# Adaptive-layernorm transformer block with rotary causal attention and top-four expert routing

A Trainium2 kernel in raw Bass, and a series of changes to it. Each change is traced through the code, then its result is given.

The kernel works on 2048 tokens of width 512 in phases: `modulation_and_projection`, `attention`, `route`, `experts` and `combine`. Within a phase every engine has its own instruction stream, and the streams are ordered only by semaphores, raised with `then_inc` and awaited with `wait_ge`. Attention takes the sixteen heads in eight steps of two: the tensor engine writes scores into `s_bank`, the scalar engine takes the exponential, the pool engine masks, and the products gather in `o_bank`. The row maxima of the next pair of heads are computed as items woven into the current step by `timeline`, and `place_max` puts their negatives into rows 96 and 97 of `q_st`, against rows of ones in `k_st`. In `route` the pool engine writes the constants, counted by `s_cst` and `s_cst2`, while the vector engine normalizes and chooses experts, the tensor engine transposes and forms logits, and the scalar engine modulates.

## The inputs

The reference program's inputs, by name, type and shape:

~~~text
L0_attn_x: float32 [1, 2048, 512]
L0_attn_Wqkv_w: float32 [1536, 512]
L0_attn_Wqkv_b: float32 [1536]
L0_ffn_gate_w: float32 [32, 512]
L0_ffn_Wg: float32 [32, 512, 192]
L0_ffn_Wu: float32 [32, 512, 192]
L0_ffn_Wd: float32 [32, 192, 512]
L0_ffn_cWg: float32 [16, 512, 128]
L0_ffn_cWu: float32 [16, 512, 128]
L0_ffn_cWd: float32 [16, 128, 512]
L0_c: float32 [1, 512]
L0_wmod: float32 [512, 3072]
~~~

## The kernel

This version passes the check below. Parts that the changes do not touch are left out, as marked.

~~~python
from contextlib import ExitStack
import numpy as np
import concourse.bass as bass
from concourse import mybir
F32 = mybir.dt.float32
F32R = mybir.dt.float32r
F16 = mybir.dt.float16
I32 = mybir.dt.int32
U32 = mybir.dt.uint32
ALU = mybir.AluOpType
ACT = mybir.ActivationFunctionType
AX = mybir.AxisListType
P = 128
T, D = 2048, 512
H, DH = 16, 32
KT = D // P
TT = T // P
CH = 512
NCH = T // CH
EPS = 1e-5
GROUPS_1, GROUPS_2 = (0, 1, 2), (3, 4, 5)
SWAP = [(i + DH // 2) % DH for i in range(DH)]
# ... lines 23 to 32 left out
def mod_row(nc, out, wmod, silu_cb):
    for k in range(KT):
        last = nc.tensor.matmul(out[:, :], silu_cb[:, k], wmod[:, k], start=(k == 0), stop=(k == KT - 1))
    return last
def gate_floor(nc, dve, out, gate, scratch, step, before):
    n = [before]
    def link(ins):
        n[0] += 1
        ins.then_inc(step, 1)
        dve.wait_ge(step, n[0])
# ... lines 43 to 48 left out
def modulation_and_projection(nc, d, keep):
    with ExitStack() as ctx:
        sb = lambda name, shape, dt=F32: ctx.enter_context(nc.sbuf_tensor(name, shape, dt))
        sem = lambda name: ctx.enter_context(nc.semaphore(name))
        pb = lambda name: ctx.enter_context(nc.psum_tensor(name, [P, CH], F32))
# ... lines 54 to 108 left out
        JOBS = 8
# ... lines 110 to 159 left out
        def _(act):
            act.wait_ge(s_small, 48)
            nc.scalar.activation(silu_c[:, :], c_col[:, :], ACT.Silu).then_inc(s_silu, 1)
            act.wait_ge(s_const, 4)
            def modulate(c, b):
                act.wait_ge(s_mv, c + 1)
                nc.scalar.activation(std[:, :], meanvar[:, :, 1], ACT.Sqrt, bias=eps_col[:, :]).then_inc(s_std, 1)
                for k in range(KT):
                    act.wait_ge(s_tp, c * KT + k + 1)
                    if k == 0:
                        act.wait_ge(s_modc, 2)
                    nc.scalar.activation(h_t[:, b, k], tp[k % 2][:, :], ACT.Identity, bias=mod_col[:, 0, k:k + 1],
                                         scale=mod_col[:, 1, k:k + 1]).then_inc(s_ht, 1)
            def chunk(c, b, last):
                for j in range(JOBS):
                    act.wait_ge(s_pj, c * 12 + j + 1)
                    if j >= 2:
                        act.wait_ge(s_cos, c * JOBS + j - 1)
                        act.wait_ge(s_sw, c * JOBS + j - 1)
                    nc.scalar.activation(biased[:, j % 2], pj[j % 4][:, :], ACT.Identity,
                                         bias=b_qk[:, j:j + 1]).then_inc(s_bi, 1)
                    act.wait_ge(s_rot, c * JOBS + j + 1)
                    if j >= 2:
                        act.wait_ge(s_store[j % 2], (c * (JOBS // 2) + j // 2) * 32)
                    nc.scalar.activation(part_hi[:, j % 2], rotated[:, j % 2], ACT.Copy).then_inc(s_hi, 1)
                if not last:
                    modulate(c + 1, 1 - b)
                for p in range(2):
                    act.wait_ge(s_store[p], (c + 1) * (JOBS * 16))
            modulate(0, 0)
            with act.Fori(0, NCH // 2 - 1) as pair:
                chunk(pair * 2, 0, False)
                chunk(pair * 2 + 1, 1, False)
            chunk(NCH - 2, 0, False)
            chunk(NCH - 1, 1, True)
        @block.vector
        def _(dve):
# ... lines 197 to 212 left out
            def mod_part(i):
                dve.wait_ge(s_mod, i + 1)
                nc.vector.tensor_scalar(mod_col[:, i], pm[i][:, 0:KT], float(i), None,
                                        ALU.add).then_inc(s_modc, 1)
            def chunk(c, last):
                for j in range(JOBS):
                    n = c * JOBS + j
                    wait_apart(dve, s_bi, n + 1, s_x0)
                    if j >= 2:
                        dve.wait_ge(s_rot, n - 1)
                    nc.vector.stream_shuffle(swapped[:, j % 2], biased[:, j % 2], SWAP).then_inc(s_sw, 1)
                    dve.wait_ge(s_sw, n + 1)
                    nc.vector.tensor_tensor(swapped[:, j % 2], swapped[:, j % 2], sin_t[:, bass.ds(c * CH, CH)],
                                            ALU.mult).then_inc(s_sw2, 1)
                    dve.wait_ge(s_sw2, n + 1)
                    dve.wait_ge(s_cos, n + 1)
                    if j >= 2:
                        dve.wait_ge(s_lo, n - 1)
                        dve.wait_ge(s_hi, n - 1)
                    nc.vector.tensor_tensor(rotated[:, j % 2], by_cos[:, j % 2], swapped[:, j % 2],
                                            ALU.add).then_inc(s_rot, 1)
                    dve.wait_ge(s_hi, n + 1)
                    if j >= 2:
                        dve.wait_ge(s_store[j % 2], (c * (JOBS // 2) + j // 2) * 32)
                    nc.vector.tensor_tensor(part_lo[:, j % 2], rotated[:, j % 2], part_hi[:, j % 2],
                                            ALU.subtract).then_inc(s_lo, 1)
                if not last:
                    ln(c + 1, False)
                for t in range(4):
                    dve.wait_ge(s_pj, c * 12 + JOBS + t + 1)
                    nc.vector.tensor_tensor(v_all[:, bass.ds(c * 4 + t, 1), :, 0:DH].rearrange("p o h w -> p (o h) w"),
                                            pj[t % 4][:, :].rearrange("p (h w) -> p h w", w=DH),
                                            b_v[:, :].rearrange("p (h w) -> p h w", w=DH), ALU.add).then_inc(s_v, 1)
            dve.wait_ge(s_x0, 16)
            ln(0, True)
            mod_part(0)
            mod_part(1)
            dve.wait_ge(s_tab, 16 * 8)
            with dve.Fori(0, NCH // 2 - 1) as pair:
                chunk(pair * 2, False)
                chunk(pair * 2 + 1, False)
            chunk(NCH - 2, False)
            chunk(NCH - 1, True)
            dve.wait_ge(s_mod, 3)
            gate_floor(nc, dve, gate_row[:, 0], pm[0][:, :], floor_t, s_flo, 0)
        @block.tensor
        def _(pe):
            def transposes(c):
                pe.wait_ge(s_xn, c * 4 + 4)
                for k in range(KT):
                    if k >= 2:
                        pe.wait_ge(s_ht, c * KT + k - 1)
                    for t in range(4):
                        last = nc.tensor.transpose(tp[k % 2][:, t * P:(t + 1) * P], x_n[:, t, k * P:(k + 1) * P],
                                                   ident[:, :])
                    last.then_inc(s_tp, 1)
            def chunk(c, b, first, last):
                for j in range(JOBS + 4):
                    if j % 4 == 0:
                        pe.wait_ge(s_w[j // 4], 16)
                    if j >= 4:
                        pe.wait_ge(s_bi, c * JOBS + j - 3)
                    elif not first:
                        pe.wait_ge(s_v, c * 4 - 3 + j)
                    for k in range(KT):
                        if j == 0:
                            pe.wait_ge(s_ht, c * KT + k + 1)
                        if j < JOBS:
                            last_mm = nc.tensor.matmul(pj[j % 4][:, :], w_qkv[:, k, j * P:(j + 1) * P], h_t[:, b, k],
                                                       start=(k == 0), stop=(k == KT - 1))
                        else:
                            t = j - JOBS
                            last_mm = nc.tensor.matmul(pj[j % 4][:, :], h_t[:, b, k, t * P:(t + 1) * P],
                                                       w_qkv[:, k, 2 * D:3 * D], start=(k == 0), stop=(k == KT - 1))
                    last_mm.then_inc(s_pj, 1)
                if not last:
                    transposes(c + 1)
            pe.wait_ge(s_silu, 1)
            pe.wait_ge(s_const, 4)
            for g in GROUPS_1[:2]:
                pe.wait_ge(s_wmod[g], 16)
                mod_columns(nc, pm[g], wmod[:, g], silu_c).then_inc(s_mod, 1)
            transposes(0)
            chunk(0, 0, True, False)
            with pe.Fori(0, NCH // 2 - 1) as pair:
                chunk(pair * 2 + 1, 1, False, False)
                chunk(pair * 2 + 2, 0, False, False)
            chunk(NCH - 1, 1, False, True)
            pe.wait_ge(s_sb, 1)
            pe.wait_ge(s_wmod[2], 16)
            mod_row(nc, pm[0], wmod[:, 2], silu_cb).then_inc(s_mod, 1)
PAIRS = H // 2
BLK = 2 * NCH
QK_ROWS = 3 * DH
MASK = -56576.0
def block_pairs():
    return [(h, c, kt) for h in range(2) for c in range(NCH) for kt in range(0, 4 * c + 4, 2)]
def first_query(c, kt):
    return 0 if c == 0 and kt == 1 else max(0, (kt - 4 * c) * P)
def pv_until(k):
    return 40 * (k // NCH) + 2 * (k % NCH + 1) * (k % NCH + 2)
def max_units():
    return [(i, c, CH if c < i // 4 else (i % 4 + 1) * P) for i in range(TT) for c in range(i // 4 + 1)]
SLOTS = block_pairs()
UNITS = max_units()
LAST_OF_CHUNK = [n for n, (i, c, _) in enumerate(UNITS) if i % 4 == 3 and c == i // 4]
N_S = len(SLOTS)
N_BLK = 2 * N_S
KEEP_P = 8
PV_LAG = 2
FOLD_LAG = 4
UNIT_FROM, UNIT_TO = 5, N_S - 3
def max_items():
    out = []
    for n in range(len(UNITS)):
        out.append(("unit", n))
        out += [("rows", cq) for cq, last in enumerate(LAST_OF_CHUNK) if n == last + 3]
    return out + [("rows", NCH - 1)]
ITEMS = max_items()
N_I = len(ITEMS)
ROWS_ITEM = [ITEMS.index(("rows", cq)) for cq in range(NCH)]
# ... lines 334 to 340 left out
def attention(nc, d, keep):
    with ExitStack() as ctx:
        sb = lambda name, shape, dt=F32: ctx.enter_context(nc.sbuf_tensor(name, shape, dt))
        sem = lambda name: ctx.enter_context(nc.semaphore(name))
        pb = lambda name, shape: ctx.enter_context(nc.psum_tensor(name, shape, F32))
# ... lines 346 to 361 left out
        neg_cols = sb("neg_cols", [P, 2, 2, 4])
        neg_rows = sb("neg_rows", [16, 2, P], F32R)
        rden = sb("rden", [P, 4])
        out_h = sb("out_h", [P, 4, DH])
        s_bank = pb("s_bank", [P, 2, CH])
        m_bank = pb("m_bank", [P, 2, 2, CH])
        o_bank = pb("o_bank", [P, 2, CH])
        s_cst = sem("constants_set2")
        s_zero = sem("o_bank_zeroed")
        s_ld = [[sem(f"stack{b}{h}_loaded") for h in range(2)] for b in range(2)]
        s_vh = sem("v_head_copied")
        s_max = sem("max_scores_done")
        s_red = sem("max_reduced")
        s_mq = sem("max_of_chunk_done")
        s_nh = sem("neg_hi_done")
        s_nc = sem("neg_cols_done")
        s_mrow = [sem(f"neg_rows{c}_placed") for c in range(NCH)]
        s_s = sem("scores_done")
        s_exp = sem("exp_done")
# ... lines 381 to 388 left out
        s_wmod = sem("wmod_late_loaded")
        s_mod = sem("mod_done2")
        s_modc = sem("mod_copied2")
        s_flo = sem("gate_floor2")
        block = ctx.enter_context(nc.Block())
        MASKED = [n for n, (h, c, kt) in enumerate(SLOTS) if kt >= 4 * c]
        @block.sync
        def _(sp):
            parts = d["qk_parts"]
            def load(pair, b, h):
                order = [(0, 0), (0, 1), (1, 0)] if h == 0 else [(0, 1), (0, 0), (1, 0)]
                for r, (qp, kp) in enumerate(order):
                    src = bass.ds((pair * 2 + h) * DH, DH)
                    sp.dma_start(q_st[b][h][r * DH:(r + 1) * DH, :].bitcast(F32), parts[qp, 0, src, :]).then_inc(s_ld[b][h], 16)
                    sp.dma_start(k_st[b][h][r * DH:(r + 1) * DH, :].bitcast(F32), parts[kp, 1, src, :]).then_inc(s_ld[b][h], 16)
            def place_max(pair, b, cq):
                sp.wait_ge(s_red, pair * N_I + ROWS_ITEM[cq] + 1)
                for h in range(2):
                    for part in range(2):
                        r = h * 8 + part * 4
                        sp.dma_start(q_st[b][h][QK_ROWS + part:QK_ROWS + part + 1, cq * CH:(cq + 1) * CH].bitcast(F32),
                                     neg_rows[r:r + 4, cq % 2, :].bitcast(F32)).then_inc(s_mrow[cq], 16)
            def step(it, s, more):
                st = 2 * it + s
                place_max(st + 1, 1 - s, 0)
                place_max(st + 1, 1 - s, 1)
                if more:
                    sp.wait_ge(s_s, st * N_BLK + N_BLK // 2)
                    load(st + 2, s, 0)
                place_max(st + 1, 1 - s, 2)
                place_max(st + 1, 1 - s, 3)
                if more:
                    sp.wait_ge(s_s, st * N_BLK + N_BLK)
                    load(st + 2, s, 1)
            for b in range(2):
                for h in range(2):
                    load(b, b, h)
            for i, g in enumerate(GROUPS_2):
                sp.dma_start(wmod[:, i], d["wmod"].rearrange("(k p) (g n) -> g p k n", p=P, n=D)[g]).then_inc(s_wmod, 16)
            for cq in range(NCH):
                place_max(0, 0, cq)
            with sp.Fori(0, PAIRS // 2 - 1) as it:
                for s in range(2):
                    step(it, s, True)
            step(PAIRS // 2 - 1, 0, False)
            for c in range(NCH):
                sp.wait_ge(s_mrow[c], PAIRS * 64)
        @block.gpsimd
        def _(pool):
            def copy_v(head, h):
                nc.gpsimd.tensor_copy(v_h[h][:, :, :], v_all[:, :, bass.ds(head, 1), :].rearrange("p t o w -> p t (o w)")
                                      ).then_inc(s_vh, 1)
            nc.gpsimd.memset(ident16[:, :], 0.0).then_inc(s_cst, 1)
            nc.gpsimd.memset(mask16[:, :], 0.0).then_inc(s_cst, 1)
            nc.gpsimd.memset(fold[:, :], 0.0).then_inc(s_cst, 1)
            pool.wait_ge(s_cst, 3)
            nc.gpsimd.affine_select(out=ident16[:, :], in_=ident16[:, :], compare_op=ALU.not_equal, fill=1.0,
                                    base=0, pattern=[[-1, P]], channel_multiplier=1).then_inc(s_cst, 1)
            nc.gpsimd.affine_select(out=mask16[:, :], in_=mask16[:, :], compare_op=ALU.is_ge, fill=MASK,
                                    base=0, pattern=[[-1, P]], channel_multiplier=1).then_inc(s_cst, 1)
            nc.gpsimd.affine_select(out=fold[:, :], in_=fold[:, :], compare_op=ALU.not_equal, fill=1.0,
                                    base=0, pattern=[[-1, DH + 1]], channel_multiplier=1).then_inc(s_cst, 1)
            pool.wait_ge(s_cst, 6)
            nc.gpsimd.affine_select(out=fold[:, :], in_=fold[:, :], compare_op=ALU.not_equal, fill=1.0,
                                    base=-P // 2, pattern=[[-1, DH + 1]], channel_multiplier=1).then_inc(s_cst, 1)
            pool.wait_ge(s_cst, 7)
            for h in range(2):
                copy_v(h, h)
            def step(st, first, last):
                for n in MASKED:
                    h, c, kt = SLOTS[n]
                    for j in range(2):
                        blk = 2 * n + j
                        wait_apart(pool, s_exp, st * N_BLK + blk + 1, s_cst)
                        q0 = first_query(c, kt + j)
                        w = (kt + j - 4 * c) * P + P - q0
                        tile = probs[:, blk % KEEP_P, q0:q0 + w]
                        nc.gpsimd.affine_select(out=tile, in_=tile, compare_op=ALU.is_ge, fill=0.0,
                                                base=P - w, pattern=[[1, w]], channel_multiplier=-1).then_inc(s_mask, 1)
                    if c == 0 and kt == 2:
                        if h == 0 and not first:
                            wait_apart(pool, s_pv, st * N_BLK, s_cst)
                            copy_v(2 * st + 1, 1)
                        if h == 1 and not last:
                            wait_apart(pool, s_pv, st * N_BLK + N_BLK // 2, s_cst)
                            copy_v(2 * st + 2, 0)
            step(0, True, False)
# ... lines 476 to 480 left out
        def _(act):
            def copy_o(st, k, first):
                act.wait_ge(s_pv, st * N_BLK + pv_until(k))
                if not (first and k < 2):
                    act.wait_ge(s_comb, 8 * st + k - 1)
                nc.scalar.activation(o_t[:, k % 2], o_bank[:, k % 2], ACT.Copy).then_inc(s_oe, 1)
            def step(st, first, last):
                for n in range(N_S):
                    h, c, kt = SLOTS[n]
                    for j in range(2):
                        blk = 2 * n + j
                        act.wait_ge(s_s, st * N_BLK + blk + 1)
                        if not (first and blk < KEEP_P):
                            act.wait_ge(s_pv, st * N_BLK + blk - KEEP_P + 1)
                        q0 = first_query(c, kt + j)
                        nc.scalar.activation(probs[:, blk % KEEP_P, q0:], s_bank[:, blk % 2, q0:], ACT.Exp,
                                             scale=DH ** -0.5).then_inc(s_exp, 1)
                    if n >= PV_LAG and ended_chunk(n - PV_LAG) is not None:
                        copy_o(st, ended_chunk(n - PV_LAG), first)
                    if n == PV_LAG - 1 and not first:
                        copy_o(st - 1, 2 * NCH - 1, False)
                if last:
                    copy_o(st, 2 * NCH - 1, first)
            act.wait_ge(s_zero, 1)
            step(0, True, False)
            with act.Fori(0, PAIRS // 2 - 1) as it:
                for s in range(2):
                    step(2 * it + 1 + s, False, False)
            step(PAIRS - 1, False, True)
        @block.vector
        def _(dve):
            def reduce_unit(pair, y, u):
                i, c, w = UNITS[u]
                dve.wait_ge(s_max, pair * N_I + y + 1)
                nc.vector.tensor_reduce(max_part[:, :, i, c], m_bank[:, y % 2, :, 0:w], AX.X, ALU.max).then_inc(s_red, 1)
            def max_of_chunk(pair, cq):
                m = pair * NCH + cq
                dve.wait_ge(s_red, pair * N_I + ITEMS.index(("unit", LAST_OF_CHUNK[cq])) + 1)
                nc.vector.tensor_reduce(max_q[:, :, :], max_part[:, :, 4 * cq:4 * cq + 4, 0:cq + 1], AX.X,
                                        ALU.max).then_inc(s_mq, 1)
                dve.wait_ge(s_mq, m + 1)
                nc.vector.tensor_scalar(neg_hi[:, :, :], max_q[:, :, :], -1.0, None, ALU.mult).then_inc(s_nh, 1)
                dve.wait_ge(s_nh, m + 1)
                nc.vector.tensor_copy(neg_cols[:, :, 0], neg_hi[:, :, :]).then_inc(s_nc, 1)
                nc.vector.scalar_tensor_tensor(neg_cols[:, :, 1], max_q[:, :, :], -1.0, neg_hi[:, :, :], ALU.mult,
                                               ALU.subtract).then_inc(s_nc, 1)
            def copy_rows(pair, y, cq, first):
                dve.wait_ge(s_max, pair * N_I + y + 1)
                if cq >= 2:
                    dve.wait_ge(s_mrow[cq - 2], (pair + 1) * 64)
# ... lines 531 to 533 left out
            def item(pair, y, first):
                what, arg = ITEMS[y]
                if what == "rows":
                    copy_rows(pair, y, arg, first)
                else:
                    reduce_unit(pair, y, arg)
                    if arg in LAST_OF_CHUNK:
                        max_of_chunk(pair, LAST_OF_CHUNK.index(arg))
            def normalize(st, k, head):
                h, c = divmod(k, 4)
                dve.wait_ge(s_comb, 8 * st + k + 1)
                o = o_bank[:, k % 2, 0:4 * (DH + 1)].rearrange("p (i w) -> p i w", i=4)
                nc.vector.reciprocal(rden[:, :], o[:, :, DH]).then_inc(s_rd, 1)
                dve.wait_ge(s_rd, 8 * st + k + 1)
                nc.vector.tensor_tensor(out_h[:, :, :], o[:, :, 0:DH], rden[:, :].unsqueeze(2).to_broadcast([P, 4, DH]),
                                        ALU.mult).then_inc(s_norm, 1)
                dve.wait_ge(s_norm, 8 * st + k + 1)
                cols = bass.ds(head * DH, DH)
                nc.vector.tensor_tensor(out_h[:, :, :], out_h[:, :, :], gate_row[:, 0:1, cols].to_broadcast([P, 4, DH]),
                                        ALU.mult).then_inc(s_og, 1)
                dve.wait_ge(s_og, 8 * st + k + 1)
                nc.vector.tensor_tensor(x_all[:, 4 * c:4 * c + 4, cols], x_all[:, 4 * c:4 * c + 4, cols], out_h[:, :, :],
                                        ALU.add).then_inc(s_x2, 1)
                dve.wait_ge(s_x2, 8 * st + k + 1)
            nc.vector.memset(o_bank[:, :, :], 0.0).then_inc(s_zero, 1)
            for b in range(2):
                for h in range(2):
                    nc.vector.memset(k_st[b][h][QK_ROWS:QK_ROWS + 2, :].bitcast(F32), 1.0).then_inc(s_zero, 1)
            for y in range(N_I):
                item(0, y, True)
            for i in range(2):
                dve.wait_ge(s_mod, i + 1)
                nc.vector.tensor_scalar(mod_col[:, 2 + i], s_bank[:, i, 0:KT], float(i), None, ALU.add).then_inc(s_modc, 1)
            dve.wait_ge(s_mod, 3)
            gate_floor(nc, dve, gate_row[:, 1], o_bank[:, 1], floor_t, s_flo, 0)
            def step(st, first, last):
                for what, arg in timeline(first, last):
                    if what == "item":
                        item(st + 1, arg, False)
                    elif what == "fold":
                        normalize(st, arg, 2 * st + arg // NCH)
                    elif what == "fold before":
                        normalize(st - 1, arg, 2 * st - 2 + arg // NCH)
# ... lines 577 to 582 left out
        def _(pe):
# ... lines 584 to 596 left out
            def item(pair, b, y, first):
                if not (first and y < 2):
                    pe.wait_ge(s_red, pair * N_I + y - 1)
                what, arg = ITEMS[y]
                if what == "unit":
                    unit(pair, b, y, arg)
                else:
                    pe.wait_ge(s_nc, 2 * (pair * NCH + arg) + 2)
                    nc.tensor.transpose(m_bank[0:16, y % 2, 0, 0:P], neg_cols[:, :, :, :].rearrange("p h s i -> p (h s i)"),
                                        ident[:, :]).then_inc(s_max, 1)
            def scores(st, s, n, first):
                h, c, kt = SLOTS[n]
                for j in range(2):
# ... lines 610 to 613 left out
                    nc.tensor.matmul(s_bank[:, blk % 2, q0:], k_st[s][h][:, (kt + j) * P:(kt + j + 1) * P],
                                     q_st[s][h][:, c * CH + q0:(c + 1) * CH], start=True, stop=True).then_inc(s_s, 1)
            def pv(st, n, first):
                h, c, kt = SLOTS[n]
# ... lines 618 to 633 left out
                                            probs[:, (2 * n + j) % KEEP_P, q0:], start=(kt == 0), stop=(kt == 4 * c + 2))
                    last.then_inc(s_pv, 1)
            def fold_o(st, k):
                pe.wait_ge(s_oe, 8 * st + k + 1)
                for i in range(4):
                    last = nc.tensor.matmul(o_bank[:, k % 2, i * (DH + 1):(i + 1) * (DH + 1)], o_t[:, k % 2, i * P:(i + 1) * P],
                                            fold[:, :], start=True, stop=True)
                last.then_inc(s_comb, 1)
            pe.wait_ge(s_cst, 7)
            pe.wait_ge(s_zero, 5)
            for h in range(2):
                pe.wait_ge(s_ld[0][h], 96)
            late = [(i, m) for i in range(2) for m in range(KT)]
            for y in range(N_I):
                item(0, 0, y, True)
                if y >= N_I // 2 and y % 2 == 0 and late:
                    i, m = late.pop(0)
                    pe.wait_ge(s_wmod, 48)
                    last = mod_columns(nc, s_bank[:, i], wmod[:, i], silu_c, [m])
                    if m == KT - 1:
                        last.then_inc(s_mod, 1)
            mod_row(nc, o_bank[:, 1], wmod[:, 2], silu_cb).then_inc(s_mod, 1)
            pe.wait_ge(s_modc, 2)
            def step(st, s, first, last, loaded):
                for what, arg in timeline(first, last):
                    if what == "scores":
                        h, c, kt = SLOTS[arg]
                        if h == 0 and kt == 0:
                            pe.wait_ge(s_mrow[c], (st + 1) * 64)
                        scores(st, s, arg, first)
                    elif what == "pv":
                        pv(st, arg, first)
                    elif what == "pv before":
                        pv(st - 1, arg, False)
                    elif what == "item":
                        if arg == 0:
                            for h in range(2):
                                pe.wait_ge(s_ld[1 - s][h], loaded * 96)
                        item(st + 1, 1 - s, arg, False)
                    elif what == "fold":
                        fold_o(st, arg)
                    elif what == "fold before":
                        fold_o(st - 1, arg)
            step(0, 0, True, False, 1)
            with pe.Fori(0, PAIRS // 2 - 1) as it:
                step(2 * it + 1, 1, False, False, it + 2)
                step(2 * it + 2, 0, False, False, it + 2)
            step(PAIRS - 1, 1, False, True, None)
def timeline(first, last):
    out = []
    for n in range(N_S + FOLD_LAG if last else N_S):
        if n < N_S:
            out.append(("scores", n))
        if not last:
            out += [("item", y) for y in items_of(n)]
        if n < FOLD_LAG:
            k = ended_chunk(n - FOLD_LAG)
            if not first and k is not None:
                out.append(("fold before", k))
        elif ended_chunk(n - FOLD_LAG) is not None:
            out.append(("fold", ended_chunk(n - FOLD_LAG)))
        if n < PV_LAG:
            if not first:
                out.append(("pv before", N_S + n - PV_LAG))
        elif n - PV_LAG < N_S:
            out.append(("pv", n - PV_LAG))
    return out
E_N, TOP = 32, 4
SLOT_TILE = 320
SUBS = [(0, P), (P, P), (2 * P, SLOT_TILE - 2 * P)]
REGION = -(-T // SLOT_TILE) * SLOT_TILE
N_MORE = REGION // SLOT_TILE - 1
CHUNKS = E_N // 2
ALL_SLOTS = E_N * REGION
PAIRS_MAX = CHUNKS + T * TOP // SLOT_TILE
LISTED = CHUNKS + E_N
ROWS = T * TOP
I_BIG, I_SMALL = 192, 128
I_REST = I_BIG - P
GU_COLS = 2 * I_BIG
SATURATED = 16.6355
def weight_buffers(nc, ctx):
    sb = lambda name, shape: ctx.enter_context(nc.sbuf_tensor(name, shape, F32))
    sem = lambda name: ctx.enter_context(nc.semaphore(name))
# ... lines 718 to 726 left out
def load_expert(eng, d, keep, e, b):
    eng.dma_start(keep["w_gu"][b][:, :, :], d["w_gu"][bass.ds(e, 1)].rearrange("o (k p) n -> p (o k) n", p=P)
                  ).then_inc(keep["w_gu_loaded"][b], 16)
    w_d, loaded = keep["w_d"][b], keep["w_d_loaded"][b]
    eng.dma_start(w_d[:, 0, :], d["w_d"][bass.ds(e, 1), 0:P].rearrange("o p n -> p (o n)")).then_inc(loaded, 16)
    for rows in (slice(0, I_REST), slice(I_REST, 2 * I_REST)):
        eng.dma_start(w_d[rows, 1, :], d["w_d"][bass.ds(e, 1), P:I_BIG].rearrange("o p n -> p (o n)")).then_inc(loaded, 16)
def load_chunk(eng, d, keep, c):
    eng.dma_start(keep["c_gu"][:, :, :], d["w_gu_s"][bass.ds(c, 1)].rearrange("o (k p) n -> p (o k) n", p=P)
# ... lines 736 to 738 left out
def route(nc, d, keep):
    with ExitStack() as ctx:
        sb = lambda name, shape, dt=F32: ctx.enter_context(nc.sbuf_tensor(name, shape, dt))
        sem = lambda name: ctx.enter_context(nc.semaphore(name))
        pb = lambda name, shape: ctx.enter_context(nc.psum_tensor(name, shape, F32))
# ... lines 744 to 847 left out
        @block.gpsimd
        def _(pool):
            nc.gpsimd.iota(blank[:, :], [[0, 5], [1, P]], base=ROWS, channel_multiplier=0).then_inc(s_cst, 1)
            nc.gpsimd.memset(zero_rows[:, :], 0.0).then_inc(s_cst, 1)
            nc.gpsimd.memset(ones_h[:, :], 1.0).then_inc(s_cst, 1)
            nc.gpsimd.memset(eps_col[:, :], EPS).then_inc(s_cst, 1)
            nc.gpsimd.memset(ones_f[:, :], 1.0).then_inc(s_cst, 1)
            pool.wait_ge(s_cst, 5)
            nc.gpsimd.affine_select(out=before[:, :], in_=ones_h[:, :], compare_op=ALU.is_gt, fill=0.0,
                                    base=0, pattern=[[1, P]], channel_multiplier=-1).then_inc(s_cst2, 1)
            nc.gpsimd.iota(expert_no[:, :], [[1, E_N]], base=0, channel_multiplier=0,
                           allow_small_or_imprecise_dtypes=True).then_inc(s_cst2, 1)
            nc.gpsimd.iota(region_of[:, :], [[REGION, E_N]], base=0, channel_multiplier=0,
                           allow_small_or_imprecise_dtypes=True).then_inc(s_cst2, 1)
            nc.gpsimd.iota(row_no[:, :, :], [[1, TOP], [TOP * P, TT]], base=0, channel_multiplier=TOP).then_inc(s_cst2, 1)
            nc.gpsimd.iota(start_v[:, :, :], [[SLOT_TILE, N_MORE], [2 * REGION, CHUNKS]], base=SLOT_TILE,
                           channel_multiplier=0, allow_small_or_imprecise_dtypes=True).then_inc(s_cst2, 1)
            nc.gpsimd.iota(number_1[:, :], [[0, 1]], base=1, channel_multiplier=1,
                           allow_small_or_imprecise_dtypes=True).then_inc(s_cst2, 1)
            nc.gpsimd.iota(first_i[:, 0:1], [[0, 1]], base=0, channel_multiplier=1).then_inc(s_cst2, 1)
            nc.gpsimd.iota(first_i[:, 1:2], [[0, 1]], base=0, channel_multiplier=2 * REGION).then_inc(s_cst2, 1)
            pool.wait_ge(s_blank, 16)
            for c in range(NCH):
                b = c % 2
                pool.wait_ge(s_slot, c + 1)
                for t in range(4):
                    for k in range(TOP):
                        nc.gpsimd.indirect_dma_start(
                            out=d["slots"], out_offset=bass.IndirectOffsetOnAxis(ap=slot_i[:, c, k, t:t + 1], axis=0),
                            in_=row_no[:, k, 4 * c + t:4 * c + t + 1], in_offset=None).then_inc(s_scat, 16)
            pool.wait_ge(s_scat, 16 * TOP * TT)
        @block.scalar
        def _(act):
            def modulate(c, b):
                act.wait_ge(s_mv, c + 1)
                nc.scalar.activation(std[:, :], meanvar[:, :, 1], ACT.Sqrt, bias=eps_col[:, :]).then_inc(s_std, 1)
                for k in range(KT):
                    act.wait_ge(s_tp, c * KT + k + 1)
                    nc.scalar.activation(h_t[:, b, k], tp[k % 2][:, :], ACT.Identity, bias=mod_col[:, 2, k:k + 1],
                                         scale=mod_col[:, 3, k:k + 1]).then_inc(s_ht, 1)
            modulate(0, 0)
            for c in range(NCH):
                if c + 1 < NCH:
                    modulate(c + 1, (c + 1) % 2)
                act.wait_ge(s_d, c * 2 + 1)
                nc.scalar.activation(top_exp[:, :, :], top_logit[:, :, :], ACT.Exp).then_inc(s_e, 1)
        @block.vector
        def _(dve):
            spread_e = lambda ap: ap.unsqueeze(1).to_broadcast([P, 4, E_N])
            def normalize(c, b):
                for t in range(4):
                    nc.vector.bn_stats(stats[:, t], x_all[:, c * 4 + t]
                                       ).then_inc(s_st, 1)
                dve.wait_ge(s_st, c * 4 + 4)
                for t in range(4):
                    last = nc.vector.bn_aggr(meanvar[:, t], stats[:, t])
                last.then_inc(s_mv, 1)
                dve.wait_ge(s_std, c + 1)
                nc.vector.reciprocal(rstd[:, :], std[:, :]).then_inc(s_rs, 1)
                dve.wait_ge(s_rs, c + 1)
                for t in range(4):
                    nc.vector.tensor_scalar(x_n[:, b, t], x_all[:, c * 4 + t],
                                            meanvar[:, t, 0:1], rstd[:, t:t + 1],
                                            ALU.subtract, ALU.mult).then_inc(s_xn, 1)
            def choose(c, b):
                steps = [0]
                def link(ins, wait=True):
                    steps[0] += 1
                    ins.then_inc(chain, 1)
                    if wait:
                        dve.wait_ge(chain, c * LINKS + steps[0])
                spread_k = lambda ap: ap.unsqueeze(1).to_broadcast([P, TOP, 4, E_N])
                dve.wait_ge(s_lg, c + 1)
                link(nc.vector.tensor_copy(logits[:, :, :], lg[b][:, :, :]), False)
                link(nc.vector.tensor_scalar(capped[:, :, :], lg[b][:, :, :], SATURATED, None, ALU.min))
                for t in range(4):
                    link(nc.vector.max(top_v[:, t], capped[:, t]), t == 3)
                for t in range(4):
                    link(nc.vector.max_index(top_i[:, t], top_v[:, t], capped[:, t]), t == 3)
                link(nc.vector.tensor_copy(top_f[:, :, :], top_i[:, :, :]))
                link(nc.vector.tensor_tensor(onehot[:, :, :, :],
                                             top_f[:, :, 0:TOP].rearrange("p t k -> p k t").unsqueeze(3).to_broadcast([P, TOP, 4, E_N]),
                                             expert_no[:, :].unsqueeze(1).unsqueeze(1).to_broadcast([P, TOP, 4, E_N]),
# ... lines 931 to 951 left out
                link(nc.vector.tensor_reduce(top_sum[:, :], top_exp[:, :, :].rearrange("p k t -> p t k"), AX.X, ALU.add))
                link(nc.vector.reciprocal(top_rec[:, :], top_sum[:, :]))
                link(nc.vector.tensor_tensor(weights[:, :, 4 * c:4 * c + 4], top_exp[:, :, :],
                                             top_rec[:, :].unsqueeze(1).to_broadcast([P, TOP, 4]), ALU.mult))
                assert steps[0] == LINKS
            LINKS = 22
            with nc.allow_low_precision("a count of zero"):
                nc.vector.memset(count_h[:, :], 0.0).then_inc(s_zc, 1)
            dve.wait_ge(s_zc, 1)
            dve.wait_ge(s_gw, 16)
            dve.wait_ge(s_cst2, 8)
            normalize(0, 0)
            for c in range(NCH):
                if c + 1 < NCH:
                    if c >= 1:
                        dve.wait_ge(s_xns[(c + 1) % 2], 16 * ((c + 1) // 2))
                    normalize(c + 1, (c + 1) % 2)
                choose(c, c % 2)
            last = [NCH * LINKS]
            def link(ins):
                last[0] += 1
                ins.then_inc(chain, 1)
                dve.wait_ge(chain, last[0])
# ... lines 975 to 988 left out
            nc.vector.tensor_scalar(n_pairs[:, 0:1], flag_sum[:, N_MORE * CHUNKS - 1:], float(CHUNKS), None,
                                    ALU.add).then_inc(s_list, 1)
            dve.wait_ge(s_list, 2)
        @block.tensor
        def _(pe):
            pe.wait_ge(s_gw, 16)
            pe.wait_ge(s_cst2, 8)
            def route_logits(c, b):
                pe.wait_ge(s_xn, c * 4 + 4)
                for k in range(KT):
                    if k >= 2:
                        pe.wait_ge(s_ht, c * KT + k - 1)
                    for t in range(4):
                        last = nc.tensor.transpose(tp[k % 2][:, t * P:(t + 1) * P], x_n[:, b, t, k * P:(k + 1) * P],
                                                   ident[:, :])
                    last.then_inc(s_tp, 1)
                pe.wait_ge(s_ht, (c + 1) * KT)
                for t in range(4):
                    for k in range(KT):
# ... lines 1008 to 1011 left out
            for c in range(NCH):
# ... lines 1013 to 1020 left out
                nc.tensor.matmul(pos[:, b], ones_h[:, :], count_h[:, :].unsqueeze(1).to_broadcast([P, 4, E_N]),
                                 start=False, stop=True).then_inc(s_pos, 1)
                if c + 1 < NCH:
                    route_logits(c + 1, 1 - b)
            pe.wait_ge(s_d, 2 * NCH)
            nc.tensor.matmul(tot, ones_h[:, :], count_h[:, :], start=True, stop=True).then_inc(s_tot, 1)
SMALL_SCALE = 0.05
JOBS_GU = [("big", 0, P), ("big", P, P), ("big", 2 * P, P), ("small", 0, P), ("small", P, P)]
def experts(nc, d, keep):
    with ExitStack() as ctx:
        sb = lambda name, shape, dt=F32: ctx.enter_context(nc.sbuf_tensor(name, shape, dt))
        sem = lambda name: ctx.enter_context(nc.semaphore(name))
        pb = lambda name, shape: ctx.enter_context(nc.psum_tensor(name, shape, F32))
# ... lines 1034 to 1150 left out
            def modulate(g, k):
                act.wait_ge(s_tp, g * KT + k + 1)
                nc.scalar.activation(x_t[:, k], tp[k % 2][:, 0:SLOT_TILE], ACT.Identity, bias=mod_col[:, 2, k:k + 1],
                                     scale=mod_col[:, 3, k:k + 1]).then_inc(s_xt[0], 1)
# ... lines 1155 to 1210 left out
            def modulate(g, k):
                dve.wait_ge(s_tp, g * KT + k + 1)
                nc.vector.tensor_scalar(x_t[:, k], tp[k % 2][:, 0:SLOT_TILE], mod_col[:, 3, k:k + 1], mod_col[:, 2, k:k + 1],
                                        ALU.mult, ALU.add).then_inc(s_xt[1], 1)
# ... lines 1215 to 1264 left out
        def _(pe):
# ... lines 1266 to 1275 left out
            THREE = ((0, 0), (0, 1), (1, 0))
# ... lines 1277 to 1316 left out
def combine(nc, d, keep):
    with ExitStack() as ctx:
        sb = lambda name, shape, dt=F32: ctx.enter_context(nc.sbuf_tensor(name, shape, dt))
        sem = lambda name: ctx.enter_context(nc.semaphore(name))
        x_all, gate_row, weights = (keep[n] for n in ("x_all", "gate_row", "weights"))
        BUFS = 4
# ... lines 1323 to 1334 left out
        def _(sp):
            for t in range(TT):
                if t >= BUFS:
                    sp.wait_ge(s_acc, 3 * (t - BUFS) + 3)
                sp.dma_start(y_in[t % BUFS][:, :, :], y_view[t]).then_inc(s_in[t % BUFS], 16)
# ... lines 1340 to 1373 left out
        def _(pool):
            for t in range(TT):
                pool.wait_ge(s_acc, 3 * t + 3)
                nc.gpsimd.tensor_tensor(acc[t % 2][:, :], acc[t % 2][:, :], gate_row[:, 1], ALU.mult).then_inc(s_gate, 1)
def adaln_moe_kernel(nc, d):
    scratch = lambda name, shape, dt=F32: nc.dram_tensor(name, shape, dt, kind="Internal").ap()
# ... lines 1380 to 1385 left out
    with ExitStack() as ctx:
        sb = lambda name, shape, dt=F32: ctx.enter_context(nc.sbuf_tensor(name, shape, dt))
# ... lines 1388 to 1398 left out
        with ExitStack() as early:
            v_all = early.enter_context(nc.sbuf_tensor("v_all", [P, TT, H, DH + 1], F32))
# ... lines 1401 to 1412 left out
def kernel(**inputs):
# ... lines 1414 to 1436 left out
    d = {n: nc.dram_tensor(f"in_{n}", v.shape, mybir.dt.from_np(v.dtype), kind="ExternalInput").ap() for n, v in arrays.items()}
    d["out"] = nc.dram_tensor("out", (T, D), F32, kind="ExternalOutput").ap()
# ... lines 1439 to 1442 left out
~~~

## The check

Each version is built for the chip and then run in the instruction-level simulator with its race detector on. The run must end, and the outputs must be finite and agree with the reference within bounds. A version can fail by a data race (a PSUM bank conflict among them), a semaphore race, a deadlock, NaN or inf, wrong values, a read of memory that it has not written, or a refusal by the build. The simulator fills memory that was never written with NaN and refuses most reads of bytes that still belong to an earlier tile.

## Change 1, to the kernel above

This one passes the check and is taken as given; some later changes start from it.

~~~diff
--- before.py
+++ after.py
@@ -368,6 +368,7 @@
         o_bank = pb("o_bank", [P, 2, CH])
         s_cst = sem("constants_set2")
         s_zero = sem("o_bank_zeroed")
+        s_lead = [[sem(f"stack{b}{h}_leading_loaded") for h in range(2)] for b in range(2)]
         s_ld = [[sem(f"stack{b}{h}_loaded") for h in range(2)] for b in range(2)]
         s_vh = sem("v_head_copied")
         s_max = sem("max_scores_done")
@@ -395,12 +396,16 @@
         @block.sync
         def _(sp):
             parts = d["qk_parts"]
-            def load(pair, b, h):
+            def load(pair, b, h, leading=(True, False)):
                 order = [(0, 0), (0, 1), (1, 0)] if h == 0 else [(0, 1), (0, 0), (1, 0)]
-                for r, (qp, kp) in enumerate(order):
-                    src = bass.ds((pair * 2 + h) * DH, DH)
-                    sp.dma_start(q_st[b][h][r * DH:(r + 1) * DH, :].bitcast(F32), parts[qp, 0, src, :]).then_inc(s_ld[b][h], 16)
-                    sp.dma_start(k_st[b][h][r * DH:(r + 1) * DH, :].bitcast(F32), parts[kp, 1, src, :]).then_inc(s_ld[b][h], 16)
+                src = bass.ds((pair * 2 + h) * DH, DH)
+                for lead in leading:
+                    for r, (qp, kp) in enumerate(order):
+                        if ((qp, kp) == (0, 0)) == lead:
+                            done = (s_lead if lead else s_ld)[b][h]
+                            rows = slice(r * DH, (r + 1) * DH)
+                            sp.dma_start(q_st[b][h][rows, :].bitcast(F32), parts[qp, 0, src, :]).then_inc(done, 16)
+                            sp.dma_start(k_st[b][h][rows, :].bitcast(F32), parts[kp, 1, src, :]).then_inc(done, 16)
             def place_max(pair, b, cq):
                 sp.wait_ge(s_red, pair * N_I + ROWS_ITEM[cq] + 1)
                 for h in range(2):
@@ -420,9 +425,11 @@
                 if more:
                     sp.wait_ge(s_s, st * N_BLK + N_BLK)
                     load(st + 2, s, 1)
-            for b in range(2):
+            for leading in ((True,), (False,)):
                 for h in range(2):
-                    load(b, b, h)
+                    load(0, 0, h, leading)
+            for h in range(2):
+                load(1, 1, h)
             for i, g in enumerate(GROUPS_2):
                 sp.dma_start(wmod[:, i], d["wmod"].rearrange("(k p) (g n) -> g p k n", p=P, n=D)[g]).then_inc(s_wmod, 16)
             for cq in range(NCH):
@@ -642,9 +649,11 @@
             pe.wait_ge(s_cst, 7)
             pe.wait_ge(s_zero, 5)
             for h in range(2):
-                pe.wait_ge(s_ld[0][h], 96)
+                pe.wait_ge(s_lead[0][h], 32)
             late = [(i, m) for i in range(2) for m in range(KT)]
             for y in range(N_I):
+                if y == N_I - 1:
+                    mod_row(nc, o_bank[:, 1], wmod[:, 2], silu_cb).then_inc(s_mod, 1)
                 item(0, 0, y, True)
                 if y >= N_I // 2 and y % 2 == 0 and late:
                     i, m = late.pop(0)
@@ -652,14 +661,15 @@
                     last = mod_columns(nc, s_bank[:, i], wmod[:, i], silu_c, [m])
                     if m == KT - 1:
                         last.then_inc(s_mod, 1)
-            mod_row(nc, o_bank[:, 1], wmod[:, 2], silu_cb).then_inc(s_mod, 1)
             pe.wait_ge(s_modc, 2)
-            def step(st, s, first, last, loaded):
+            def step(st, s, first, last, loaded, loaded_next):
                 for what, arg in timeline(first, last):
                     if what == "scores":
                         h, c, kt = SLOTS[arg]
                         if h == 0 and kt == 0:
                             pe.wait_ge(s_mrow[c], (st + 1) * 64)
+                        if c == 0 and kt == 0:
+                            pe.wait_ge(s_ld[s][h], loaded * 64)
                         scores(st, s, arg, first)
                     elif what == "pv":
                         pv(st, arg, first)
@@ -668,17 +678,17 @@
                     elif what == "item":
                         if arg == 0:
                             for h in range(2):
-                                pe.wait_ge(s_ld[1 - s][h], loaded * 96)
+                                pe.wait_ge(s_lead[1 - s][h], loaded_next * 32)
                         item(st + 1, 1 - s, arg, False)
                     elif what == "fold":
                         fold_o(st, arg)
                     elif what == "fold before":
                         fold_o(st - 1, arg)
-            step(0, 0, True, False, 1)
+            step(0, 0, True, False, 1, 1)
             with pe.Fori(0, PAIRS // 2 - 1) as it:
-                step(2 * it + 1, 1, False, False, it + 2)
-                step(2 * it + 2, 0, False, False, it + 2)
-            step(PAIRS - 1, 1, False, True, None)
+                step(2 * it + 1, 1, False, False, it + 1, it + 2)
+                step(2 * it + 2, 0, False, False, it + 2, it + 2)
+            step(PAIRS - 1, 1, False, True, PAIRS // 2, None)
 def timeline(first, last):
     out = []
     for n in range(N_S + FOLD_LAG if last else N_S):
@@ -885,6 +895,7 @@
                     act.wait_ge(s_tp, c * KT + k + 1)
                     nc.scalar.activation(h_t[:, b, k], tp[k % 2][:, :], ACT.Identity, bias=mod_col[:, 2, k:k + 1],
                                          scale=mod_col[:, 3, k:k + 1]).then_inc(s_ht, 1)
+            act.wait_ge(s_cst, 5)
             modulate(0, 0)
             for c in range(NCH):
                 if c + 1 < NCH:
@@ -918,6 +929,8 @@
                         dve.wait_ge(chain, c * LINKS + steps[0])
                 spread_k = lambda ap: ap.unsqueeze(1).to_broadcast([P, TOP, 4, E_N])
                 dve.wait_ge(s_lg, c + 1)
+                if c == 0:
+                    dve.wait_ge(s_cst2, 8)
                 link(nc.vector.tensor_copy(logits[:, :, :], lg[b][:, :, :]), False)
                 link(nc.vector.tensor_scalar(capped[:, :, :], lg[b][:, :, :], SATURATED, None, ALU.min))
                 for t in range(4):
@@ -958,8 +971,6 @@
             with nc.allow_low_precision("a count of zero"):
                 nc.vector.memset(count_h[:, :], 0.0).then_inc(s_zc, 1)
             dve.wait_ge(s_zc, 1)
-            dve.wait_ge(s_gw, 16)
-            dve.wait_ge(s_cst2, 8)
             normalize(0, 0)
             for c in range(NCH):
                 if c + 1 < NCH:
~~~

## Change 2, on top of change 1

~~~diff
--- before.py
+++ after.py
@@ -895,7 +895,6 @@
                     act.wait_ge(s_tp, c * KT + k + 1)
                     nc.scalar.activation(h_t[:, b, k], tp[k % 2][:, :], ACT.Identity, bias=mod_col[:, 2, k:k + 1],
                                          scale=mod_col[:, 3, k:k + 1]).then_inc(s_ht, 1)
-            act.wait_ge(s_cst, 5)
             modulate(0, 0)
             for c in range(NCH):
                 if c + 1 < NCH:
@@ -1006,6 +1005,8 @@
             pe.wait_ge(s_cst2, 8)
             def route_logits(c, b):
                 pe.wait_ge(s_xn, c * 4 + 4)
+                if c == 0:
+                    pe.wait_ge(s_cst2, 8)
                 for k in range(KT):
                     if k >= 2:
                         pe.wait_ge(s_ht, c * KT + k - 1)
~~~

The change removes the scalar engine's wait on s_cst in route and adds a wait on s_cst2 for the first chunk in route_logits. Two things are to be checked: whether the first Sqrt in modulate is ordered after the pool's memset of eps_col, and whether the s_cst2 wait in route_logits can be met without work that depends on those transposes.

The pool engine's memset of `eps_col` is the fourth of five increments of `s_cst`. The first Sqrt reads `bias=eps_col[:, :]`, and with the deleted line gone its only wait is `act.wait_ge(s_mv, c + 1)`. `s_mv` is raised by `bn_aggr` on the vector engine. Before it, that engine has waited for `s_zc`, its own memset of `count_h`, and for `s_st`, its own statistics. Its `s_cst2` wait stands in `choose`, behind `normalize(0, 0)`, which itself waits for `s_std` from this very Sqrt. No chain leads from the memset to the Sqrt.

`s_cst2` gets eight increments, one `affine_select` and seven iotas, issued behind `pool.wait_ge(s_cst, 5)` alone. They need no transpose, so the wait in `route_logits` can be met; it repeats one that the tensor engine has already passed.

That wait holds only the tensor engine. The scalar engine meets `s_tp` after its Sqrt, so the order arrives too late there. The Sqrt can read `eps_col` while the pool engine has still to write it, which is a data race.

Verdict: it fails with a data race.

Result: the version failed with a data race.

~~~text
RaceCondition: Single-core race (core 0)
READ(eps_col2) without proper synchronization with prior op WRITE(eps_col2) which is Pool instruction #329, but this READ is only synchronized with Pool instructions through #325.
Prior Instruction I-8003 :  PL Memset out=[dt.float32@eps_col2_set:[[1, 128], [1, 1]]] mode=Const constant=925353388  update:S[constants_set3]++1
Current Instruction I-8215 : ACT Activation wait:S[meanvar_done2]>=1 out=[dt.float32@std2_set:[[4, 128], [1, 4]]] in=[dt.float32@meanvar2_set+1:[[8, 128], [2, 4]], dt.float32@eps_col2_set:[[1, 128], [1, 1]], 1, 0] func=ActivationFunctionType.Sqrt  update:S[std_done2]++1
~~~

## Change 3, on top of change 1

~~~diff
--- before.py
+++ after.py
@@ -929,8 +929,6 @@
                         dve.wait_ge(chain, c * LINKS + steps[0])
                 spread_k = lambda ap: ap.unsqueeze(1).to_broadcast([P, TOP, 4, E_N])
                 dve.wait_ge(s_lg, c + 1)
-                if c == 0:
-                    dve.wait_ge(s_cst2, 8)
                 link(nc.vector.tensor_copy(logits[:, :, :], lg[b][:, :, :]), False)
                 link(nc.vector.tensor_scalar(capped[:, :, :], lg[b][:, :, :], SATURATED, None, ALU.min))
                 for t in range(4):
@@ -971,6 +969,8 @@
             with nc.allow_low_precision("a count of zero"):
                 nc.vector.memset(count_h[:, :], 0.0).then_inc(s_zc, 1)
             dve.wait_ge(s_zc, 1)
+            dve.wait_ge(s_gw, 16)
+            dve.wait_ge(s_cst2, 8)
             normalize(0, 0)
             for c in range(NCH):
                 if c + 1 < NCH:
~~~

The change removes the vector engine's s_cst2 wait from choose and puts waits on s_gw and s_cst2 before normalize(0, 0) in route. Two things are to be checked: whether expert_no and the other pool-written constants are complete before choose reads them, and whether s_gw and s_cst2 reach 16 and 8 without work that the vector engine does after these waits.

`choose` reads `expert_no`, the second of the pool engine's eight increments of `s_cst2`. The eight are the `affine_select` into `before` and iotas into `expert_no`, `region_of`, `row_no`, `start_v`, `number_1` and both columns of `first_i`. All are issued behind `pool.wait_ge(s_cst, 5)`, which counts `blank`, `zero_rows`, `ones_h`, `eps_col` and `ones_f`. `dve.wait_ge(s_cst2, 8)` now stands before `normalize(0, 0)`, and every call of `choose`, for c from 0 to 3, comes later in the same stream. A count of 8 therefore covers all thirteen writes. The scalar engine keeps `act.wait_ge(s_cst, 5)` before its Sqrt.

The pool engine reaches the eighth increment after waiting only for its own `s_cst`, ahead of its waits on `s_blank` and `s_slot`, so no vector work is needed. For `s_gw`, 16 is the count of one DMA. The kernel printed at the top holds the same two waits at this same line, and no diff since then touches what raises `s_gw` or makes it depend on vector work. Both waits can be met.

Verdict: it passes the check.

Result: the version passed the check.

## Change 4, on top of change 1

This one passes the check and is taken as given; some later changes start from it.

~~~diff
--- before.py
+++ after.py
@@ -252,9 +252,9 @@
                 chunk(pair * 2, False)
                 chunk(pair * 2 + 1, False)
             chunk(NCH - 2, False)
-            chunk(NCH - 1, True)
             dve.wait_ge(s_mod, 3)
             gate_floor(nc, dve, gate_row[:, 0], pm[0][:, :], floor_t, s_flo, 0)
+            chunk(NCH - 1, True)
         @block.tensor
         def _(pe):
             def transposes(c):
@@ -297,10 +297,10 @@
             with pe.Fori(0, NCH // 2 - 1) as pair:
                 chunk(pair * 2 + 1, 1, False, False)
                 chunk(pair * 2 + 2, 0, False, False)
-            chunk(NCH - 1, 1, False, True)
             pe.wait_ge(s_sb, 1)
             pe.wait_ge(s_wmod[2], 16)
             mod_row(nc, pm[0], wmod[:, 2], silu_cb).then_inc(s_mod, 1)
+            chunk(NCH - 1, 1, False, True)
 PAIRS = H // 2
 BLK = 2 * NCH
 QK_ROWS = 3 * DH
@@ -321,7 +321,7 @@
 KEEP_P = 8
 PV_LAG = 2
 FOLD_LAG = 4
-UNIT_FROM, UNIT_TO = 5, N_S - 3
+UNIT_FROM, UNIT_TO = 7, N_S - 3
 def max_items():
     out = []
     for n in range(len(UNITS)):
@@ -369,6 +369,7 @@
         s_cst = sem("constants_set2")
         s_zero = sem("o_bank_zeroed")
         s_lead = [[sem(f"stack{b}{h}_leading_loaded") for h in range(2)] for b in range(2)]
+        s_ones = sem("ones_of_k_set")
         s_ld = [[sem(f"stack{b}{h}_loaded") for h in range(2)] for b in range(2)]
         s_vh = sem("v_head_copied")
         s_max = sem("max_scores_done")
@@ -459,6 +460,10 @@
             nc.gpsimd.affine_select(out=fold[:, :], in_=fold[:, :], compare_op=ALU.not_equal, fill=1.0,
                                     base=-P // 2, pattern=[[-1, DH + 1]], channel_multiplier=1).then_inc(s_cst, 1)
             pool.wait_ge(s_cst, 7)
+            for b in range(2):
+                for h in range(2):
+                    nc.gpsimd.memset(k_st[b][h][QK_ROWS:QK_ROWS + 2, :].bitcast(F32), 1.0).then_inc(s_ones, 1)
+            pool.wait_ge(s_ones, 4)
             for h in range(2):
                 copy_v(h, h)
             def step(st, first, last):
@@ -563,9 +568,6 @@
                                         ALU.add).then_inc(s_x2, 1)
                 dve.wait_ge(s_x2, 8 * st + k + 1)
             nc.vector.memset(o_bank[:, :, :], 0.0).then_inc(s_zero, 1)
-            for b in range(2):
-                for h in range(2):
-                    nc.vector.memset(k_st[b][h][QK_ROWS:QK_ROWS + 2, :].bitcast(F32), 1.0).then_inc(s_zero, 1)
             for y in range(N_I):
                 item(0, y, True)
             for i in range(2):
@@ -647,12 +649,12 @@
                                             fold[:, :], start=True, stop=True)
                 last.then_inc(s_comb, 1)
             pe.wait_ge(s_cst, 7)
-            pe.wait_ge(s_zero, 5)
             for h in range(2):
                 pe.wait_ge(s_lead[0][h], 32)
             late = [(i, m) for i in range(2) for m in range(KT)]
             for y in range(N_I):
                 if y == N_I - 1:
+                    pe.wait_ge(s_zero, 1)
                     mod_row(nc, o_bank[:, 1], wmod[:, 2], silu_cb).then_inc(s_mod, 1)
                 item(0, 0, y, True)
                 if y >= N_I // 2 and y % 2 == 0 and late:
@@ -662,6 +664,7 @@
                     if m == KT - 1:
                         last.then_inc(s_mod, 1)
             pe.wait_ge(s_modc, 2)
+            pe.wait_ge(s_ones, 4)
             def step(st, s, first, last, loaded, loaded_next):
                 for what, arg in timeline(first, last):
                     if what == "scores":
~~~

## Change 5, on top of change 4

~~~diff
--- before.py
+++ after.py
@@ -463,7 +463,6 @@
             for b in range(2):
                 for h in range(2):
                     nc.gpsimd.memset(k_st[b][h][QK_ROWS:QK_ROWS + 2, :].bitcast(F32), 1.0).then_inc(s_ones, 1)
-            pool.wait_ge(s_ones, 4)
             for h in range(2):
                 copy_v(h, h)
             def step(st, first, last):
~~~

The change removes the pool engine's own wait on s_ones between its memsets of the k_st ones rows and its first copy_v calls. Two things are to be checked: whether the copy_v calls touch no bytes that those memsets write, and whether the tensor engine's remaining s_ones wait orders all four memsets before scores reads k_st.

`copy_v` reads `v_all` and writes `v_h[h]`; the four memsets before it write rows 96 and 97 of the `k_st` stacks. They have no byte in common. On the tensor engine `pe.wait_ge(s_ones, 4)` stands before the first `step`, and each memset adds one, so `scores` reads `k_st` after all four. Both places hold.

What decides is the pool engine itself. Core k of the eight Q7 cores serves partitions 16k to 16k+15 of every instruction; taken as counted from the instruction's first partition, a memset of two rows starting at 96 is the work of core 0. `copy_v` covers 128 partitions, and there partitions 96 to 111 belong to core 6. The Trainium skill's "GPSIMD Engine Reference" states that consecutive pool instructions are no barrier: a core starts the next one as soon as its own share is done.

Core 6 has no share in the memset of `k_st[1][1]`, and the last pool wait, `s_cst` at 7, precedes all four memsets. Core 6 can write `v_h[0]` while core 0 still writes the same sixteen partitions: a race between Q7 cores.

Verdict: it fails with a data race.

Result: the version failed with a data race.

~~~text
RaceCondition: Serialization hazard (Pool instruction with Q7 core 0 writing SBUF partitions 96-111 then Pool instruction with Q7 core 6 writing SBUF partitions 96-111): the earlier instruction is Pool instruction #57 and engine Pool is only synchronized with Pool instructions through #53 when the current instruction issues; two Q7 cores both reading, or both writing, the same 16 SBUF partitions at the same time can corrupt data and hang the Pool engine (seen on trn2 hardware). Make the Pool engine wait for the earlier instruction's completion before it issues the current one.
Earlier instruction:
I-1852 :  PL Memset out=[dt.float32@k_st11_set+196608:[[2048, 2], [1, 2048]]] mode=Const constant=1065353216  update:S[ones_of_k_set]++1
Current instruction:
[cut]
~~~

## Change 6, on top of change 4

~~~diff
--- before.py
+++ after.py
@@ -568,6 +568,9 @@
                                         ALU.add).then_inc(s_x2, 1)
                 dve.wait_ge(s_x2, 8 * st + k + 1)
             nc.vector.memset(o_bank[:, :, :], 0.0).then_inc(s_zero, 1)
+            for b in range(2):
+                for h in range(2):
+                    nc.vector.memset(k_st[b][h][QK_ROWS:QK_ROWS + 2, :].bitcast(F32), 1.0).then_inc(s_zero, 1)
             for y in range(N_I):
                 item(0, y, True)
             for i in range(2):
@@ -649,6 +652,7 @@
                                             fold[:, :], start=True, stop=True)
                 last.then_inc(s_comb, 1)
             pe.wait_ge(s_cst, 7)
+            pe.wait_ge(s_zero, 5)
             for h in range(2):
                 pe.wait_ge(s_lead[0][h], 32)
             late = [(i, m) for i in range(2) for m in range(KT)]
~~~

The change adds vector-engine memsets of the k_st ones rows, keeps those on the pool engine, and makes the tensor engine wait for s_zero to reach 5 before the first items. Two things are to be checked: whether the vector and pool writes to the same k_st rows are ordered against each other, and whether s_zero reaches 5 without work that follows the tensor engine's wait.

The vector engine now runs four memsets of `k_st[b][h][QK_ROWS:QK_ROWS + 2, :]`, rows 96 and 97, directly after its memset of `o_bank`. No `dve.wait_ge` stands before them in this block. The pool engine runs four memsets of the same rows behind `pool.wait_ge(s_cst, 7)`, and all seven counts of `s_cst` come from the pool engine's own constants. The vector memsets raise `s_zero` and the pool memsets raise `s_ones`. The pool engine waits for no `s_zero` and the vector engine for no `s_ones`, so the two writes of `k_st[0][0]` have no order in either direction.

`s_zero` gets one count from `o_bank` and four from `k_st`, all issued before the first item, so 5 is reached without tensor work. That wait and `pe.wait_ge(s_ones, 4)` order the tensor engine's reads behind both writers, but not the writers against each other.

The first pair of memsets, on `k_st[0][0]`, already breaks the rule. Both store 1.0, so a chip would end with the same bytes; the unordered double write is still a data race under the check.

Verdict: it fails with a data race.

Result: the version failed with a data race.

~~~text
RaceCondition: Single-core race (core 0)
WRITE(k_st00) without proper synchronization with prior op WRITE(k_st00) which is DVE instruction #206, but this WRITE is only synchronized with DVE instructions through #204.
Prior Instruction I-4026 : DVE Memset out=[dt.float32@k_st00_set+196608:[[2048, 2], [1, 2048]]] mode=Const constant=1065353216  update:S[o_bank_zeroed]++1
Current Instruction I-1849 :  PL Memset wait:S[constants_set2]>=7 out=[dt.float32@k_st00_set+196608:[[2048, 2], [1, 2048]]] mode=Const constant=1065353216  update:S[ones_of_k_set]++1
~~~

## Change 7, on top of change 4

~~~diff
--- before.py
+++ after.py
@@ -321,7 +321,7 @@
 KEEP_P = 8
 PV_LAG = 2
 FOLD_LAG = 4
-UNIT_FROM, UNIT_TO = 7, N_S - 3
+UNIT_FROM, UNIT_TO = 5, N_S - 3
 def max_items():
     out = []
     for n in range(len(UNITS)):
@@ -932,8 +932,6 @@
                         dve.wait_ge(chain, c * LINKS + steps[0])
                 spread_k = lambda ap: ap.unsqueeze(1).to_broadcast([P, TOP, 4, E_N])
                 dve.wait_ge(s_lg, c + 1)
-                if c == 0:
-                    dve.wait_ge(s_cst2, 8)
                 link(nc.vector.tensor_copy(logits[:, :, :], lg[b][:, :, :]), False)
                 link(nc.vector.tensor_scalar(capped[:, :, :], lg[b][:, :, :], SATURATED, None, ALU.min))
                 for t in range(4):
@@ -974,6 +972,8 @@
             with nc.allow_low_precision("a count of zero"):
                 nc.vector.memset(count_h[:, :], 0.0).then_inc(s_zc, 1)
             dve.wait_ge(s_zc, 1)
+            dve.wait_ge(s_gw, 16)
+            dve.wait_ge(s_cst2, 8)
             normalize(0, 0)
             for c in range(NCH):
                 if c + 1 < NCH:
~~~

The change returns UNIT_FROM to 5 and moves the vector engine's s_cst2 wait in route from choose to before normalize(0, 0), together with a wait on s_gw. Two things are to be checked: whether items_of gives the tensor and vector engines a schedule in which each place_max is ready for its scores, and whether pool-written constants are complete before choose reads them.

`UNIT_FROM` returns to 5, the value in the kernel printed at the top, and `ITEMS`, `SLOTS` and `timeline` are those of that kernel, so `items_of` has the same inputs. Readiness does not rest on the slot. The 44 items are counted by index: `place_max` waits for `s_red` at 8, 17, 30 and 44 within a pair, then issues four DMAs of 16 per chunk. `scores` waits for `s_mrow[c]` at `(st + 1) * 64`, exactly those four per pair. Item 0 waits for `s_lead` of the next pair, whose last load, from pair 2 on, follows `s_s` at the previous step's 80 blocks, work that stands earlier in the tensor stream. The vector engine walks the same `timeline`.

In `route` the pool engine raises `s_cst2` eight times, by the write of `before` and seven iotas, all behind `pool.wait_ge(s_cst, 5)`. `dve.wait_ge(s_cst2, 8)` before `normalize(0, 0)` precedes every `choose`, so `expert_no` and the rest are complete there. The pool engine needs no vector work for these counts, and `s_gw` is awaited at the line where the printed kernel awaits it, with its producer untouched.

Verdict: it passes the check.

Result: the version passed the check.

## Change 8, to the kernel above

~~~diff
--- before.py
+++ after.py
@@ -918,6 +918,8 @@
                         dve.wait_ge(chain, c * LINKS + steps[0])
                 spread_k = lambda ap: ap.unsqueeze(1).to_broadcast([P, TOP, 4, E_N])
                 dve.wait_ge(s_lg, c + 1)
+                if c == 0:
+                    dve.wait_ge(s_cst2, 8)
                 link(nc.vector.tensor_copy(logits[:, :, :], lg[b][:, :, :]), False)
                 link(nc.vector.tensor_scalar(capped[:, :, :], lg[b][:, :, :], SATURATED, None, ALU.min))
                 for t in range(4):
@@ -958,8 +960,6 @@
             with nc.allow_low_precision("a count of zero"):
                 nc.vector.memset(count_h[:, :], 0.0).then_inc(s_zc, 1)
             dve.wait_ge(s_zc, 1)
-            dve.wait_ge(s_gw, 16)
-            dve.wait_ge(s_cst2, 8)
             normalize(0, 0)
             for c in range(NCH):
                 if c + 1 < NCH:
~~~

The change moves the vector engine's s_cst2 wait in route from before normalize(0, 0) into the first choose, and drops its s_gw wait. Two things are to be checked: whether every constant that choose reads is complete at its first read, and whether the scalar engine's first read of eps_col in modulate is ordered after the pool's memset of it.

`choose` reads pool-written constants such as `expert_no`. The wait `dve.wait_ge(s_cst2, 8)` now stands in the call with c equal to 0, before its first `link`, and later calls follow in the same stream. The eight increments of `s_cst2` cover every constant issued behind `pool.wait_ge(s_cst, 5)`, and through that wait the five before it. This place holds.

The memset of `eps_col` is the fourth increment of `s_cst`. On the scalar engine `modulate(0, 0)` begins with `act.wait_ge(s_mv, c + 1)` and then reads `bias=eps_col[:, :]`; no wait on `s_cst` stands in that stream. The only possible carrier is `s_mv`, raised by `bn_aggr`. With both lines before `normalize(0, 0)` gone, the vector engine has waited there only for `s_zc` and `s_st`, both its own.

The moved wait cannot help, since `normalize(0, 0)` waits for `s_std`, which this Sqrt raises, before `choose` is reached. The first Sqrt can therefore read `eps_col` before the pool engine has written it, and the read is a data race.

Verdict: it fails with a data race.

Result: the version failed with a data race.

~~~text
RaceCondition: Single-core race (core 0)
READ(eps_col2) without proper synchronization with prior op WRITE(eps_col2) which is Pool instruction #329, but this READ is only synchronized with Pool instructions through #325.
Prior Instruction I-7989 :  PL Memset out=[dt.float32@eps_col2_set:[[1, 128], [1, 1]]] mode=Const constant=925353388  update:S[constants_set3]++1
Current Instruction I-8201 : ACT Activation wait:S[meanvar_done2]>=1 out=[dt.float32@std2_set:[[4, 128], [1, 4]]] in=[dt.float32@meanvar2_set+1:[[8, 128], [2, 4]], dt.float32@eps_col2_set:[[1, 128], [1, 1]], 1, 0] func=ActivationFunctionType.Sqrt  update:S[std_done2]++1
~~~

## Change 9, on top of change 4

~~~diff
--- before.py
+++ after.py
@@ -932,8 +932,6 @@
                         dve.wait_ge(chain, c * LINKS + steps[0])
                 spread_k = lambda ap: ap.unsqueeze(1).to_broadcast([P, TOP, 4, E_N])
                 dve.wait_ge(s_lg, c + 1)
-                if c == 0:
-                    dve.wait_ge(s_cst2, 8)
                 link(nc.vector.tensor_copy(logits[:, :, :], lg[b][:, :, :]), False)
                 link(nc.vector.tensor_scalar(capped[:, :, :], lg[b][:, :, :], SATURATED, None, ALU.min))
                 for t in range(4):
@@ -974,6 +972,8 @@
             with nc.allow_low_precision("a count of zero"):
                 nc.vector.memset(count_h[:, :], 0.0).then_inc(s_zc, 1)
             dve.wait_ge(s_zc, 1)
+            dve.wait_ge(s_gw, 16)
+            dve.wait_ge(s_cst2, 8)
             normalize(0, 0)
             for c in range(NCH):
                 if c + 1 < NCH:
~~~

The change takes the vector engine's s_cst2 wait out of the first choose in route and places it, with a wait on s_gw, ahead of normalize(0, 0). Two things are to be checked: whether the producers of s_gw and s_cst2 can finish before any vector work from normalize onward, and whether the earlier s_cst2 wait covers each pool-written constant that choose reads.

The eight increments of `s_cst2` come from the pool engine: one `affine_select` into `before` and seven iotas. Ahead of them it waits only for `s_cst` at 5, which its own `blank` iota and four memsets supply. Its waits on `s_blank` and `s_slot` come afterwards, so the count of 8 needs no vector instruction. `s_gw` at 16 is the count of one DMA. The kernel printed at the top awaits it at this same line of the vector stream, and the diffs since then leave whatever raises it untouched. Both waits before `normalize(0, 0)` can be met.

`choose` runs for c from 0 to 3, and each call stands later in the vector stream than `dve.wait_ge(s_cst2, 8)`. `expert_no` is the second of the eight writes, followed by `region_of`, `row_no`, `start_v`, `number_1` and the two columns of `first_i`. The pool engine issued them after `s_cst` reached 5, so `ones_h`, `ones_f` and `eps_col` are finished too. The deleted wait asked for the same count later, and the scalar engine keeps `act.wait_ge(s_cst, 5)` for its Sqrt.

Verdict: it passes the check.

Result: the version passed the check.
